# A change to a kernel

A Trainium2 kernel in raw Bass. Each change is traced through the code before it is run; then its result is given, and at the end why.

## The inputs

From the reference program:

~~~python
kernel_name = 'mk_cond_resid_d2_seqx_r4_9ea1a3'
_drawn_inputs = setup_inputs
def setup_inputs(seed: int=0):
    np.random.seed(seed)
    _w = jnp.asarray
    def _rec_inputs():
        import jax
        import jax.numpy as jnp
        _rk = jax.random.key(seed)
        x = -7.109e-05 + 0.9999 * jax.random.normal(jax.random.fold_in(_rk, 1), (8, 256, 1024), jnp.float32)
        _lenS = 256 - jax.random.randint(jax.random.fold_in(_rk, 7), (8,), 0, max(1, 256 // 4) + 1, jnp.int32)
        _lenS2 = 256 - jax.random.randint(jax.random.fold_in(_rk, 8), (8,), 0, max(1, 256 // 4) + 1, jnp.int32)
        itok_B_1_14 = jax.random.randint(jax.random.fold_in(_rk, 11), (8,), 1, 15, jnp.int32)
        itok_B_0_7 = jax.random.randint(jax.random.fold_in(_rk, 12), (8,), 0, 8, jnp.int32)
        return (x, itok_B_1_14, itok_B_0_7)
    x, itok_B_1_14, itok_B_0_7 = _rec_inputs()
    def _L0_cond_setup():
        import jax, jax.numpy as jnp
        import numpy as np
        B, S, D_IN = (8, 512, 1024)
        A, D_OUT = (16, 1024)
        key = jax.random.key(seed)
        k1, k2, k3 = jax.random.split(key, 3)
        x = jax.random.normal(k1, (B, S, D_IN), dtype=jnp.float32)
        weight = jax.random.normal(k2, (A, D_OUT, D_IN), dtype=jnp.float32) * 0.02
        adapter_ids = jax.random.randint(k3, (B,), 0, A, dtype=jnp.int64)
        return {'x': x, 'weight': weight, 'adapter_ids': adapter_ids}
    _L0_cond_all = _L0_cond_setup()
    _L0_cond_in = {k: v for k, v in _L0_cond_all.items() if k in ('weight',)}
    del _L0_cond_all
    def _L1_cond_setup():
        import jax, jax.numpy as jnp
        import numpy as np
        TOP_K = 2
        LANG_BIAS = 5.0
        SCALING = 32.0 / 16.0
        LANGUAGE_PAD_ID = -1
        key = jax.random.key(seed)
        ks = jax.random.split(key, 6)
        B, T, D, O, E, R = (4, 512, 1024, 1024, 8, 16)
        x = jax.random.normal(ks[0], (B, T, D), dtype=jnp.float32)
        language_ids = jax.random.randint(ks[1], (B,), 0, E).astype(jnp.int64)
        W = jax.random.normal(ks[2], (O, D), dtype=jnp.float32) * (1.0 / np.sqrt(D))
        Wr = jax.random.normal(ks[3], (E, D), dtype=jnp.float32) * (1.0 / np.sqrt(D))
        A = jax.random.normal(ks[4], (E, R, D), dtype=jnp.float32) * (1.0 / np.sqrt(D))
        Bm = jax.random.normal(ks[5], (O, R), dtype=jnp.float32) * 0.0
        Bm = jnp.broadcast_to(Bm, (E, O, R)) + jax.random.normal(ks[5], (E, O, R), dtype=jnp.float32) * 0.02
        return {'x': x, 'language_ids': language_ids, 'W': W, 'Wr': Wr, 'A': A, 'B': Bm}
    _L1_cond_all = _L1_cond_setup()
    _L1_cond_in = {k: v for k, v in _L1_cond_all.items() if k in ('W', 'Wr', 'A', 'B')}
    del _L1_cond_all
    return {'x': x, 'itok_B_1_14': itok_B_1_14, 'itok_B_0_7': itok_B_0_7, 'L0_cond_weight': _L0_cond_in['weight'], 'L1_cond_W': _L1_cond_in['W'], 'L1_cond_Wr': _L1_cond_in['Wr'], 'L1_cond_A': _L1_cond_in['A'], 'L1_cond_B': _L1_cond_in['B']}
def setup_inputs(seed=0):
    import zlib
    import numpy as np
    out = dict(_drawn_inputs(seed))
    spreads = {}
    factors = {'L1_cond_Wr': 2.95}
    for name, (base, spread) in spreads.items():
        noise = np.random.default_rng([zlib.crc32(name.encode()), seed]).standard_normal(out[name].shape)
        drawn = base * np.exp(spread * noise) if base else spread * noise
        out[name] = jnp.asarray(drawn.astype(out[name].dtype))
    for name, factor in factors.items():
        out[name] = (out[name] * factor).astype(out[name].dtype)
    return out
~~~

## The kernel

This version passes the check below. Parts that the changes do not touch are left out, as marked.

~~~python
from contextlib import ExitStack
import concourse.bass as bass
from concourse import mybir
F32 = mybir.dt.float32
F32R = mybir.dt.float32r
BF16 = mybir.dt.bfloat16
I32 = mybir.dt.int32
U32 = mybir.dt.uint32
ALU = mybir.AluOpType
ACT = mybir.ActivationFunctionType
P = 128
NB = 8
TOK = 256
D = 1024
K = D // P
OT = D // P
NE = 8
R = 16
ER = NE * R
NT = TOK // P
LANG_BIAS = 5.0
OUT_N = [256, 384, 384]
ROW = D + ER + NE
TURN = OUT_N[0]
AR = ER + NE
H = ROW // 2
Q = H // 2
KC = K // 2
HK = KC * P
RING = 6
XP = 4
COLD = 8
WARM = 6
ASIS = 2
STEPS = 9
B11, B21, B22, T1, T2, T3, T4 = range(7)
B12 = T4
PLAIN = 1
A11, A12, A22 = range(3)
S2, S3, S1, S4 = range(4)
A21 = S4
CD, CX, CC, CB = 0, 2, 4, 6
PRODUCTS = ["P1", "P2", "P6", "P7", "P4", "P5", "P3"]
SNAPS = ["s1", "u2", "u3", "p5"]
def diagonal(k):
    at = (ROW - TURN + k * P) if k * P < TURN else (AR + k * P - TURN)
    if at + P <= H:
        return [(0, at, 0, P)]
    if at >= H:
        return [(1, at - H, 0, P)]
    return [(0, at, 0, H - at), (1, 0, H - at, P - H + at)]
def build(nc, xT, adapter_ids, lang_ids, w_adapt, w_res, b_lora, out):
    with ExitStack() as ctx:
        def sb(name, shape, dt=F32):
            return ctx.enter_context(nc.sbuf_tensor(name, shape, dt))
# ... lines 56 to 59 left out
        def sem(name):
            return ctx.enter_context(nc.semaphore(name))
        w_at, w_hl, w_raw = [], [], []
# ... lines 63 to 72 left out
        x_hl, s_hl = sb_two("x_hl", [P, K, 2, TOK], F32R, "s_hl", [P, 4, 2, KC, P], F32R)
        x_raw = sb("x_raw", [P, K, TOK])
        y_hl = sb("y_hl", [P, 3, 2, KC, P], F32R)
        out_sb = sb("out_sb", [P, NT, ROW])
        ident = sb("ident", [P, P])
# ... lines 78 to 92 left out
        ps = ctx.enter_context(nc.psum_tensor("ps", [P, 8, 512], F32))
# ... lines 94 to 96 left out
        first_in = [sem(f"first_in{i}") for i in range(2)]
        early_in = [sem(f"early_in{i}") for i in range(2 * OT - RING)]
        w_in = [sem(f"w_in{k}") for k in range(K)]
        t_in = [sem(f"t_in{k}") for k in range(KC)]
        t4_in = [sem(f"t4_in{k}") for k in range(KC)]
        b_in = sem("b_in")
        zeros_set = sem("zeros_set")
        consts = sem("consts")
        bias_done = sem("bias_done")
        w_diag = sem("w_diag")
        t_diag = sem("t_diag")
        t4_diag = sem("t4_diag")
        w_high = sem("w_high")
        w_split = sem("w_split")
        b_high = sem("b_high")
        b_split = sem("b_split")
        t_sum = sem("t_sum")
        t4_sum = sem("t4_sum")
        t_high = [sem(f"t_high{i}") for i in range(4)]
        t_split = [sem(f"t_split{i}") for i in range(4)]
        x_high = sem("x_high")
# ... lines 118 to 120 left out
        half_done = sem("half_done")
        y_part = sem("y_part")
        y_sum = sem("y_sum")
        y_high = sem("y_high")
        y_split = sem("y_split")
        a21_high = sem("a21_high")
        a21_split = sem("a21_split")
        plain_done = sem("plain_done")
        s_sum = sem("s_sum")
        s_high = sem("s_high")
        s_split = sem("s_split")
# ... lines 132 to 144 left out
        def products_by(b, name, run):
            return (b - PLAIN) * 14 + PRODUCTS.index(name) * 2 + run + 1
        def snaps_by(b, name, run):
            return (b - PLAIN) * 8 + SNAPS.index(name) * 2 + run + 1
        def wait_evac(engine, b, piece):
            if 0 <= b < PLAIN:
                engine.wait_ge(evac_plain, b * 8 + piece + 1)
            elif b >= PLAIN:
                engine.wait_ge(evac, (b - PLAIN) * 8 + piece + 1)
        def banks(b):
            return [at + run for at in ((CC, CX, CD, CB) if b < PLAIN else (CD, CB, CC, CX)) for run in range(2)]
        def wait_bank(engine, b, bank):
            if b >= 0:
                wait_evac(engine, b, banks(b).index(bank))
        def stage1_bank(o):
            return (CD, CD + 1, CB, CB + 1)[o % 4]
        def h_bank(b, t):
            return banks(b)[4 * t]
        def result(b, piece):
            skip = AR if piece % 4 == 0 else 0
            return banks(b)[piece], slice(skip, Q), piece // 4, slice((piece % 4) * Q + skip, (piece % 4 + 1) * Q)
        def ring(b, m):
            return m if b == 0 else RING + (b - 1) * 2 * OT + m
        def half_row(b, m, tensors, early):
            if b == 0 and m >= RING:
                return early[(m - RING) // 4][:, (m - RING) % 4]
            return tensors[:, ring(b, m) % RING]
        def plain_operand(k, side):
            return ((B11, B12) if k < KC else (B21, B22))[side]
        def y_of(side, t):
            return x_raw[:, side * KC:(side + 1) * KC, t * P:(t + 1) * P]
        S_AT = {S1: (1, 1), S2: (0, 0), S3: (0, 1), S4: (1, 0)}
        block = ctx.enter_context(nc.Block())
        @block.sync
        def _(sp):
            def adapter(b):
                return sp.value_load(adapter_ids[0:1, bass.ds(b, 1)], min_val=0, max_val=w_adapt.shape[0] - 1)
            def load_x(b):
                if b - 1 < PLAIN:
                    sp.wait_ge(a21_split, b)
                else:
                    sp.wait_ge(s_split, (b - PLAIN) * 4)
                for i in range(XP):
                    ks = slice(i * K // XP, (i + 1) * K // XP)
                    sp.dma_start(x_raw[:, ks, :], xT[b, :, ks, :]).then_inc(x_in[i], 16)
            def load_a(b, a_id, m):
                g = ring(b, m)
# ... lines 192 to 201 left out
            def load_half(to, k, side, landed):
                if side == 0:
                    sp.dma_start(to, w_res[k, :, TURN:TURN + H]).then_inc(landed, 16)
                else:
                    sp.dma_start(to[:, 0:ROW - TURN - H], w_res[k, :, TURN + H:ROW]).then_inc(landed, 16)
                    sp.dma_start(to[:, ROW - TURN - H:H], w_res[k, :, 0:TURN]).then_inc(landed, 16)
            def load_w(k):
                for side in range(2):
                    load_half(w_raw[plain_operand(k, side)][:, k % KC, 1, :], k, side, w_in[k])
            def load_t(k):
                load_half(w_raw[T1][:, k, 1, :], k, 1, t_in[k])
                load_half(w_raw[T3][:, k, 1, :], k + KC, 1, t_in[k])
                load_half(w_raw[T2][:, k, 1, :], k, 0, t_in[k])
            def load_t4(k):
                sp.wait_ge(plain_done, PLAIN * 4)
                load_half(w_raw[T4][:, k, 1, :], k + KC, 0, t4_in[k])
            def load_b():
                sp.dma_start(b_raw[:, 1, 0:D - TURN], b_lora[:, TURN:D]).then_inc(b_in, 16)
                sp.dma_start(b_raw[:, 1, D - TURN:D], b_lora[:, 0:TURN]).then_inc(b_in, 16)
            def store(b, t, part):
                rows = slice(t * P, (t + 1) * P)
                if part == 0:
                    wait_evac(sp, b, 4 * t + 3)
                    sp.dma_start(out[b, rows, TURN:D], out_sb[:, t, AR:AR + D - TURN]).then_inc(stored[t], 16)
                else:
                    sp.dma_start(out[b, rows, 0:TURN], out_sb[:, t, ROW - TURN:ROW]).then_inc(stored[t], 16)
# ... lines 228 to 241 left out
            load_b()
            for m in range(RING):
                load_a(1, a_id, m)
            sp.wait_ge(half_done, 2 * OT)
            load_t(0)
            load_t(1)
            load_x(1)
            load_t(2)
            load_t(3)
            a_next = adapter(2)
            for b in range(1, NB):
                for m in range(RING, 2 * OT):
                    load_a(b, a_id, m)
                    at = m - RING
                    if at in (0, 2, 4, 6):
                        store(b - 1, at // 4, at // 2 % 2)
                    elif b == PLAIN and at // 2 < KC:
                        load_t4(at // 2)
                if b + 1 < NB:
                    a_id = a_next
                    for m in range(RING):
# ... lines 263 to 272 left out
        def _(pool):
            iota_be = out_sb[:, 1, 0:NB * NE]
            nc.gpsimd.memset(ident[:], 0.0).then_inc(consts, 1)
            pool.wait_ge(consts, 1)
            nc.gpsimd.affine_select(out=ident[:], in_=ident[:], compare_op=ALU.not_equal, fill=1.0, base=0,
                                    pattern=[[-1, P]], channel_multiplier=1).then_inc(consts, 1)
            nc.gpsimd.iota(iota8[:], pattern=[[1, NE]], base=0, channel_multiplier=0,
                           allow_small_or_imprecise_dtypes=True).then_inc(consts, 1)
            nc.gpsimd.iota(iota_be, pattern=[[0, NB], [1, NE]], base=0, channel_multiplier=0,
                           allow_small_or_imprecise_dtypes=True).then_inc(consts, 1)
            pool.wait_ge(consts, 4)
            def add_identity(op, k, side, done):
                for s, at, first, n in diagonal(k):
                    if s == side:
                        to = w_raw[op][:, k % KC, 1, at:at + n]
                        nc.gpsimd.tensor_tensor(to, to, ident[:, first:first + n], ALU.add).then_inc(done, 1)
            T_DIAG = [sum(s == 1 for j in (k, k + KC) for s, *_ in diagonal(j)) + sum(s == 0 for s, *_ in diagonal(k))
                      for k in range(KC)]
            T4_DIAG = [sum(s == 0 for s, *_ in diagonal(k + KC)) for k in range(KC)]
            def sum_t(k):
                t1, t2, t3 = (w_raw[op][:, k, 1, :] for op in (T1, T2, T3))
                pool.wait_ge(t_diag, sum(T_DIAG[:k + 1]))
                nc.gpsimd.tensor_tensor(t3, t3, t1, ALU.subtract).then_inc(t_sum, 1)
                pool.wait_ge(t_sum, 3 * k + 1)
                nc.gpsimd.tensor_tensor(t1, t1, t2, ALU.subtract).then_inc(t_sum, 1)
                pool.wait_ge(t_sum, 3 * k + 2)
                nc.gpsimd.tensor_tensor(t2, t3, t2, ALU.add).then_inc(t_sum, 1)
            def sum_t4(k):
                pool.wait_ge(t4_diag, sum(T4_DIAG[:k + 1]))
                pool.wait_ge(t_sum, 3 * k + 3)
                t4 = w_raw[T4][:, k, 1, :]
                nc.gpsimd.tensor_tensor(t4, t4, w_raw[T2][:, k, 1, :], ALU.subtract).then_inc(t4_sum, 1)
            for k in range(K):
                pool.wait_ge(w_in[k], 48)
                for side in range(2):
                    add_identity(plain_operand(k, side), k, side, w_diag)
            for k in range(KC):
                pool.wait_ge(t_in[k], 80)
                add_identity(T1, k, 1, t_diag)
                add_identity(T3, k + KC, 1, t_diag)
                add_identity(T2, k, 0, t_diag)
                sum_t(k)
            for k in range(KC):
                pool.wait_ge(t4_in[k], 16)
                add_identity(T4, k + KC, 0, t4_diag)
                sum_t4(k)
        @block.scalar
        def _(act):
            def high_x(b, i):
                act.wait_ge(x_in[i], 16 * b + 16)
                if b > 0 and b - 1 < PLAIN:
                    act.wait_ge(half_done, b * 2 * OT)
                    if i == A21:
                        act.wait_ge(plain_done, (b - 1) * 4 + 3)
                elif b > 0:
                    act.wait_ge(product, products_by(b - 1, {S2: "P6", S3: "P7", S1: "P5", S4: "P3"}[i], 1))
                ks = slice(i * K // XP, (i + 1) * K // XP)
                nc.scalar.copy(x_hl[:, ks, 0, :], x_raw[:, ks, :]).then_inc(x_high, 1)
            def high_a(b, m):
                if b == 0 and m >= RING:
                    act.wait_ge(early_in[m - RING], 16)
                else:
                    g = ring(b, m)
                    act.wait_ge(a_in[g % RING], 16 * (g // RING + (0 if g % RING == 0 else 1)))
                nc.scalar.copy(half_row(b, m, a_hl, early_hl)[:, 0, :],
                               half_row(b, m, a_raw, early_raw)[:, 1, :]).then_inc(a_high, 1)
            def high_y(b, o):
                act.wait_ge(y_sum, b * OT + o + 1)
                if o < KC:
                    nc.scalar.copy(y_hl[:, A11, 0, o, :], x_raw[:, o, 0:P]).then_inc(y_high, 1)
                else:
                    nc.scalar.copy(y_hl[:, A12:A22 + 1, 0, o - KC, :],
                                   x_raw[:, o, :].rearrange("p (t n) -> p t n", t=NT)).then_inc(y_high, 1)
            def high_w(k):
                act.wait_ge(w_in[k], 48)
                act.wait_ge(w_diag, sum(len(diagonal(j)) for j in range(k + 1)))
                for side in range(2):
                    op = plain_operand(k, side)
                    nc.scalar.copy(w_hl[op][:, k % KC, 0, :], w_raw[op][:, k % KC, 1, :]).then_inc(w_high, 1)
            def high_b():
                act.wait_ge(b_in, 32)
                nc.scalar.copy(b_hl[:, 0, :], b_raw[:, 1, :]).then_inc(b_high, 1)
            def high_t(op, k):
                if op == T4:
                    act.wait_ge(t4_sum, k + 1)
                else:
                    act.wait_ge(t_sum, 3 * k + 3)
                nc.scalar.copy(w_hl[op][:, k, 0, :], w_raw[op][:, k, 1, :]).then_inc(t_high[op - T1], 1)
            def high_a21(b):
                act.wait_ge(half_done, (b + 1) * 2 * OT)
                act.wait_ge(y_sum, (b + 1) * OT)
                nc.scalar.copy(s_hl[:, A21, 0], y_of(0, 1)).then_inc(a21_high, 1)
            def high_s(b, s):
                act.wait_ge(s_sum, (b - PLAIN) * 4 + {S1: 1, S3: 2, S2: 3, S4: 4}[s])
                nc.scalar.copy(s_hl[:, s, 0], y_of(*S_AT[s])).then_inc(s_high, 1)
            def snapshot(b, name, run):
                after, bank, t, col = {"s1": ("P1", CX, 0, 0), "u2": ("P6", CX, 0, H),
                                       "u3": ("P7", CX, 1, 0), "p5": ("P5", CB, 1, H)}[name]
                act.wait_ge(product, products_by(b, after, run))
                act.wait_ge(stored[t], 32 * b)
                col += run * Q
                nc.scalar.copy(out_sb[:, t, col:col + Q], ps[:, bank + run, 0:Q]).then_inc(snap, 1)
            def weight_of_second(b, t):
                act.wait_ge(step, STEPS * (b * NT + t) + 2)
                nc.scalar.activation(e2[:], top[:, 0:1], ACT.Exp, bias=top[:, 1:2],
                                     scale=-1.0).then_inc(exp_done, 1)
            def high_hgT(b, t):
                act.wait_ge(hgT_done, b * NT + t + 1)
                nc.scalar.copy(hgT_hl[:, t, 0, :], ps[:, h_bank(b, t), Q:Q + P]).then_inc(hgT_high, 1)
            def plain_result(b, piece):
                bank, cols, t, to = result(b, piece)
                if b > 0:
                    act.wait_ge(stored[t], 32 * b)
                act.wait_ge(lora_done, b * 8 + piece + 1)
                nc.scalar.copy(out_sb[:, t, to], ps[:, bank, cols]).then_inc(evac_plain, 1)
            def stage1(b):
                for o in range(OT):
                    if b == 0:
                        for m in (2 * o + RING + 2, 2 * o + RING + 3):
                            if m < 2 * OT:
                                high_a(b, m)
                        high_y(b, o)
                        if o >= 2:
                            high_w(o - 2)
                        continue
                    m = 2 * o + 4
                    if RING <= m < 2 * OT:
                        high_a(b, m)
                    high_y(b, o)
                    if RING <= m < 2 * OT:
                        high_a(b, m + 1)
                    if b == PLAIN:
                        high_t(T3 if o < KC else T2, o % KC)
                        if o >= KC:
                            high_t(T4, o - KC)
            def stage2_plain(b):
                high_a21(b)
                if b == 0:
                    for k in range(OT - 2, K):
                        high_w(k)
                    high_b()
                weight_of_second(b, 0)
                for m in range(RING):
                    high_a(b + 1, m)
                high_x(b + 1, 0)
                weight_of_second(b, 1)
                high_hgT(b, 0)
                for i in range(1, XP):
                    high_x(b + 1, i)
                for piece in range(4):
                    plain_result(b, piece)
                high_hgT(b, 1)
                for piece in range(4, 8):
                    plain_result(b, piece)
            def stage2(b):
                more = b + 1 < NB
                snapshot(b, "s1", 0)
# ... lines 430 to 470 left out
                high_a(0, m)
            for b in range(NB):
                stage1(b)
                if b < PLAIN:
                    stage2_plain(b)
                else:
                    stage2(b)
        @block.vector
        def _(dve):
            def low(to, raw, high):
                return nc.vector.tensor_tensor(to, raw, high.bitcast(F32), ALU.subtract)
            def low_x(b, i):
                ks = slice(i * K // XP, (i + 1) * K // XP)
                dve.wait_ge(x_high, b * XP + i + 1)
                low(x_hl[:, ks, 1, :], x_raw[:, ks, :], x_hl[:, ks, 0, :]).then_inc(x_split, 1)
            def low_a(b, m):
                dve.wait_ge(a_high, b * 2 * OT + m + 1 - ASIS)
                hl = half_row(b, m, a_hl, early_hl)
                low(hl[:, 1, :], half_row(b, m, a_raw, early_raw)[:, 1, :], hl[:, 0, :]).then_inc(a_split, 1)
# ... lines 490 to 500 left out
            def low_y(b, o):
                dve.wait_ge(y_high, b * OT + o + 1)
                if o < KC:
                    low(y_hl[:, A11, 1, o, :], x_raw[:, o, 0:P], y_hl[:, A11, 0, o, :]).then_inc(y_split, 1)
                else:
                    low(y_hl[:, A12:A22 + 1, 1, o - KC, :], x_raw[:, o, :].rearrange("p (t n) -> p t n", t=NT),
                        y_hl[:, A12:A22 + 1, 0, o - KC, :]).then_inc(y_split, 1)
            def low_w(k):
                for side in range(2):
                    op = plain_operand(k, side)
                    dve.wait_ge(w_high, 2 * k + side + 1)
                    low(w_hl[op][:, k % KC, 1, :], w_raw[op][:, k % KC, 1, :],
                        w_hl[op][:, k % KC, 0, :]).then_inc(w_split, 1)
            def low_b():
                dve.wait_ge(b_high, 1)
                low(b_hl[:, 1, :], b_raw[:, 1, :], b_hl[:, 0, :]).then_inc(b_split, 1)
            def low_t(op, k):
                dve.wait_ge(t_high[op - T1], k + 1)
                if op == T2:
                    dve.wait_ge(t4_sum, k + 1)
                low(w_hl[op][:, k, 1, :], w_raw[op][:, k, 1, :], w_hl[op][:, k, 0, :]).then_inc(t_split[op - T1], 1)
            def low_a21(b):
                dve.wait_ge(a21_high, b + 1)
                low(s_hl[:, A21, 1], y_of(0, 1), s_hl[:, A21, 0]).then_inc(a21_split, 1)
            def sums_of_y(b):
                a11, a12, a21, a22 = y_of(0, 0), y_of(1, 0), y_of(0, 1), y_of(1, 1)
                n = (b - PLAIN) * 4
                dve.wait_ge(y_split, (b + 1) * OT)
                nc.vector.tensor_tensor(a22, a21, a22, ALU.add).then_inc(s_sum, 1)
                dve.wait_ge(s_sum, n + 1)
                nc.vector.tensor_tensor(a21, a11, a21, ALU.subtract).then_inc(s_sum, 1)
                dve.wait_ge(s_sum, n + 2)
                nc.vector.tensor_tensor(a11, a22, a11, ALU.subtract).then_inc(s_sum, 1)
                dve.wait_ge(s_sum, n + 3)
                nc.vector.tensor_tensor(a12, a12, a11, ALU.subtract).then_inc(s_sum, 1)
            def low_s(b, s):
                dve.wait_ge(s_high, (b - PLAIN) * 4 + s + 1)
                low(s_hl[:, s, 1], y_of(*S_AT[s]), s_hl[:, s, 0]).then_inc(s_split, 1)
            def gates(b, t):
                base = STEPS * (b * NT + t)
                bank = h_bank(b, t)
                if b < PLAIN:
                    dve.wait_ge(plain_done, b * 4 + 1 + t)
                    h = ps[:, bank, 0:AR]
                else:
                    name, before = (("s1", "P2"), ("u3", "P4"))[t]
                    dve.wait_ge(snap, snaps_by(b, name, 0))
                    dve.wait_ge(product, products_by(b, before, 0))
                    h = out_sb[:, t, 0:AR]
                    nc.vector.tensor_tensor(h, ps[:, bank, 0:AR], h, ALU.add).then_inc(hg_sum, 1)
                    dve.wait_ge(hg_sum, (b - PLAIN) * NT + t + 1)
                nc.vector.tensor_tensor(logits[:], h[:, ER:AR], bias[:, b * NE:(b + 1) * NE],
# ... lines 553 to 579 left out
            def low_hgT(b, t):
                dve.wait_ge(hgT_high, b * NT + t + 1)
                low(hgT_hl[:, t, 1, :], ps[:, h_bank(b, t), Q:Q + P], hgT_hl[:, t, 0, :]).then_inc(hgT_split, 1)
# ... lines 583 to 597 left out
            def stage1(b):
                for o in range(OT):
                    if b == 0:
                        for m in (2 * o + RING + 2, 2 * o + RING + 3):
                            if m < 2 * OT:
                                low_a(b, m)
                    sum_y(b, o)
                    if b > 0:
                        for m in (2 * o + 4, 2 * o + 5):
                            if RING <= m < 2 * OT:
                                low_a(b, m)
                    low_y(b, o)
                    if b == 0 and o == 2:
                        language_bias()
                    if b == 0 and o >= 2:
                        low_w(o - 2)
                    if b == PLAIN:
                        low_t(T3 if o < KC else T2, o % KC)
            def stage2_plain(b):
                if b == 0:
                    for k in range(OT - 2, K):
                        low_w(k)
                low_a21(b)
                if b == 0:
                    low_b()
                gates(b, 0)
                for m in range(RING):
                    low_a(b + 1, m)
                low_x(b + 1, 0)
                gates(b, 1)
                low_hgT(b, 0)
                for i in range(1, XP):
                    low_x(b + 1, i)
                low_hgT(b, 1)
            def stage2(b):
                more = b + 1 < NB
                sums_of_y(b)
                for s in (S2, S3, S1, S4):
                    low_s(b, s)
                if b == PLAIN:
                    for k in range(KC):
                        low_t(T4, k)
                gates(b, 0)
                if b == PLAIN:
                    for k in range(KC):
                        low_t(T1, k)
                if more:
                    for m in range(4):
                        low_a(b + 1, m)
                low_hgT(b, 0)
                if more:
                    low_x(b + 1, S2)
                    low_x(b + 1, S3)
                gates(b, 1)
                if more:
                    low_a(b + 1, 4)
                    low_a(b + 1, 5)
                    low_x(b + 1, S1)
                low_hgT(b, 1)
                finish(b, 0)
                if more:
                    low_x(b + 1, S4)
                for piece in range(1, 8):
                    finish(b, piece)
# ... lines 662 to 668 left out
                low_a(0, m)
            for b in range(NB):
                stage1(b)
                if b < PLAIN:
                    stage2_plain(b)
                else:
                    stage2(b)
        @block.tensor
        def _(pe):
# ... lines 678 to 714 left out
            def plain(k, y, into, sides, start, stop):
                for i, (yy, h) in enumerate(((y[:, 0, k % KC, :], 0), (y[:, 0, k % KC, :], 1), (y[:, 1, k % KC, :], 0))):
                    for bank, side in zip(into, sides):
                        op = plain_operand(k, side)
                        for run in range(2):
                            last = nc.tensor.matmul(ps[:, bank + run, 0:Q], yy,
                                                    w_hl[op][:, k % KC, h, run * Q:(run + 1) * Q],
                                                    start=(start and i == 0), stop=(stop and i == 2))
                return last
            def turn(b, t):
                pe.wait_ge(hg_done, b * NT + t + 1)
                nc.tensor.matmul(ps[:, h_bank(b, t), Q:Q + P], out_sb[:, t, 0:ER], ident[:], start=False, stop=True,
                                 is_transpose=True, skip_group_check=True).then_inc(hgT_done, 1)
            def lora(b, t):
                pe.wait_ge(hgT_split, b * NT + t + 1)
                if b == 0:
                    pe.wait_ge(b_split, 1)
                for piece in range(4 * t, 4 * t + 4):
                    if b >= PLAIN and piece in (6, 7):
                        pe.wait_ge(snap, snaps_by(b, "u3", piece - 6))
                    bank, cols, _, to = result(b, piece)
                    at = slice(to.start - AR, to.stop - AR)
                    for i, (g, h) in enumerate(((0, 0), (0, 1), (1, 0))):
                        last = nc.tensor.matmul(ps[:, bank, cols], hgT_hl[:, t, g, :], b_hl[:, h, at],
                                                start=False, stop=(i == 2), skip_group_check=True)
                    last.then_inc(lora_done, 1)
            def stage2_plain(b):
                wait_bank(pe, b - 1, CX + 1)
                for k in range(K):
                    pe.wait_ge(y_split, b * OT + k + 1)
                    if b == 0:
                        pe.wait_ge(w_split, 2 * k + 2)
                    last = plain(k, y_hl[:, A11 if k < KC else A12], (CC, CX), (0, 1), k == 0, k == K - 1)
                last.then_inc(plain_done, 1)
                pe.wait_ge(a21_split, b + 1)
                for side, bank in ((0, CD), (1, CB)):
                    for k in range(K):
                        y = s_hl[:, A21] if k < KC else y_hl[:, A22]
                        last = plain(k, y, (bank,), (side,), k == 0, k == K - 1)
                        if side == 1 and k == 1:
                            turn(b, 0)
                        if side == 1 and k == KC - 1:
                            last.then_inc(plain_done, 1)
                        if side == 1 and k == KC:
                            lora(b, 0)
                        if side == 1 and k == K - 2:
                            turn(b, 1)
                    last.then_inc(plain_done, 1)
                lora(b, 1)
            def multiply(y, op, bank, run, start):
                for k in range(KC):
                    for i, (yl, h) in enumerate(((0, 0), (0, 1), (1, 0))):
                        last = nc.tensor.matmul(ps[:, bank + run, 0:Q], y[:, yl, k, :],
                                                w_hl[op][:, k, h, run * Q:(run + 1) * Q],
                                                start=(start and k == 0 and i == 0), stop=(k == KC - 1 and i == 2),
                                                skip_group_check=True)
                last.then_inc(product, 1)
            def stage2(b):
                n = (b - PLAIN) * 4
                pe.wait_ge(y_split, b * OT + KC)
                for run in range(2):
                    wait_bank(pe, b - 1, CX + run)
                    multiply(y_hl[:, A11], B11, CX, run, True)
                pe.wait_ge(y_split, (b + 1) * OT)
# ... lines 779 to 815 left out
                nc.tensor.matmul(ps[:, CX, :], zeros[:, 0:P], zeros, start=True, stop=True)
            for b in range(NB):
                stage1(b)
                if b < PLAIN:
                    stage2_plain(b)
                else:
                    stage2(b)
def kernel(x, itok_B_1_14, itok_B_0_7, L0_cond_weight, L1_cond_W, L1_cond_Wr, L1_cond_A, L1_cond_B):
# ... lines 824 to 830 left out
    WT = W.T
# ... lines 832 to 844 left out
    aps = [nc.dram_tensor(name, a.shape, mybir.dt.from_np(a.dtype), kind="ExternalInput").ap()
           for name, a in arrays.items()]
    out = nc.dram_tensor("out", (NB, TOK, D), F32, kind="ExternalOutput").ap()
# ... lines 848 to 851 left out
~~~

## The check

Each version is built for the chip and then run in the instruction-level simulator with its race detector on. The run must end, and the outputs must be finite and agree with the reference within bounds. A version can fail by a data race, a semaphore race, a deadlock, NaN or inf, wrong values, a read of memory that it has not written, or a refusal by the build. The simulator fills memory that was never written with NaN and refuses most reads of bytes that still belong to an earlier tile. The race detector takes semaphore waits and drains, with what follows from them, as order. Queue order serves between TensorE's matmuls and transposes, except in the row-tile case below; on another engine it does not order a compute instruction's write after an earlier compute instruction's read, whatever the distance. It also counts as data races, when nothing orders them, two engines on one PSUM bank and 32-partition quadrant, reads included; two matmuls from different row tiles of one tiling mode into one bank and quadrant; and two Pool instructions in which different Q7 cores both read or both write the same 16 partitions, the cores being counted from each operand's start partition. A wait on an engine's compute instruction covers its earlier compute instructions. Most reads of SBUF or PSUM bytes last written under another tensor's name are refused, padding included.

## Change 1, to the kernel above

~~~diff
--- before.py
+++ after.py
@@ -97,21 +97,16 @@
         first_in = [sem(f"first_in{i}") for i in range(2)]
         early_in = [sem(f"early_in{i}") for i in range(2 * OT - RING)]
         w_in = [sem(f"w_in{k}") for k in range(K)]
-        t_in = [sem(f"t_in{k}") for k in range(KC)]
-        t4_in = [sem(f"t4_in{k}") for k in range(KC)]
         b_in = sem("b_in")
         zeros_set = sem("zeros_set")
         consts = sem("consts")
         bias_done = sem("bias_done")
         w_diag = sem("w_diag")
-        t_diag = sem("t_diag")
-        t4_diag = sem("t4_diag")
         w_high = sem("w_high")
         w_split = sem("w_split")
         b_high = sem("b_high")
         b_split = sem("b_split")
-        t_sum = sem("t_sum")
-        t4_sum = sem("t4_sum")
+        t_sum = [sem(f"t_sum{i}") for i in range(4)]
         t_high = [sem(f"t_high{i}") for i in range(4)]
         t_split = [sem(f"t_split{i}") for i in range(4)]
         x_high = sem("x_high")
@@ -125,7 +120,9 @@
         y_split = sem("y_split")
         a21_high = sem("a21_high")
         a21_split = sem("a21_split")
-        plain_done = sem("plain_done")
+        b12_used = sem("b12_used")
+        a21_used = sem("a21_used")
+        h_done = sem("h_done")
         s_sum = sem("s_sum")
         s_high = sem("s_high")
         s_split = sem("s_split")
@@ -152,7 +149,7 @@
             elif b >= PLAIN:
                 engine.wait_ge(evac, (b - PLAIN) * 8 + piece + 1)
         def banks(b):
-            return [at + run for at in ((CC, CX, CD, CB) if b < PLAIN else (CD, CB, CC, CX)) for run in range(2)]
+            return [at + run for at in ((CC, CX, CB, CD) if b < PLAIN else (CD, CB, CC, CX)) for run in range(2)]
         def wait_bank(engine, b, bank):
             if b >= 0:
                 wait_evac(engine, b, banks(b).index(bank))
@@ -173,6 +170,12 @@
             return ((B11, B12) if k < KC else (B21, B22))[side]
         def y_of(side, t):
             return x_raw[:, side * KC:(side + 1) * KC, t * P:(t + 1) * P]
+        def diagonals(k):
+            return sum(len(diagonal(j)) for j in range(k + 1))
+        def splits(k):
+            return k + 1 if k < KC else 2 * (k + 1) - KC
+        def half_of(op, h):
+            return 1 - h if op == T4 else h
         S_AT = {S1: (1, 1), S2: (0, 0), S3: (0, 1), S4: (1, 0)}
         block = ctx.enter_context(nc.Block())
         @block.sync
@@ -180,8 +183,9 @@
             def adapter(b):
                 return sp.value_load(adapter_ids[0:1, bass.ds(b, 1)], min_val=0, max_val=w_adapt.shape[0] - 1)
             def load_x(b):
-                if b - 1 < PLAIN:
-                    sp.wait_ge(a21_split, b)
+                if b == 1:
+                    sp.wait_ge(a21_split, 1)
+                    sp.wait_ge(b12_used, 1)
                 else:
                     sp.wait_ge(s_split, (b - PLAIN) * 4)
                 for i in range(XP):
@@ -208,13 +212,6 @@
             def load_w(k):
                 for side in range(2):
                     load_half(w_raw[plain_operand(k, side)][:, k % KC, 1, :], k, side, w_in[k])
-            def load_t(k):
-                load_half(w_raw[T1][:, k, 1, :], k, 1, t_in[k])
-                load_half(w_raw[T3][:, k, 1, :], k + KC, 1, t_in[k])
-                load_half(w_raw[T2][:, k, 1, :], k, 0, t_in[k])
-            def load_t4(k):
-                sp.wait_ge(plain_done, PLAIN * 4)
-                load_half(w_raw[T4][:, k, 1, :], k + KC, 0, t4_in[k])
             def load_b():
                 sp.dma_start(b_raw[:, 1, 0:D - TURN], b_lora[:, TURN:D]).then_inc(b_in, 16)
                 sp.dma_start(b_raw[:, 1, D - TURN:D], b_lora[:, 0:TURN]).then_inc(b_in, 16)
@@ -242,12 +239,7 @@
             load_b()
             for m in range(RING):
                 load_a(1, a_id, m)
-            sp.wait_ge(half_done, 2 * OT)
-            load_t(0)
-            load_t(1)
             load_x(1)
-            load_t(2)
-            load_t(3)
             a_next = adapter(2)
             for b in range(1, NB):
                 for m in range(RING, 2 * OT):
@@ -255,8 +247,6 @@
                     at = m - RING
                     if at in (0, 2, 4, 6):
                         store(b - 1, at // 4, at // 2 % 2)
-                    elif b == PLAIN and at // 2 < KC:
-                        load_t4(at // 2)
                 if b + 1 < NB:
                     a_id = a_next
                     for m in range(RING):
@@ -281,49 +271,19 @@
             nc.gpsimd.iota(iota_be, pattern=[[0, NB], [1, NE]], base=0, channel_multiplier=0,
                            allow_small_or_imprecise_dtypes=True).then_inc(consts, 1)
             pool.wait_ge(consts, 4)
-            def add_identity(op, k, side, done):
-                for s, at, first, n in diagonal(k):
-                    if s == side:
-                        to = w_raw[op][:, k % KC, 1, at:at + n]
-                        nc.gpsimd.tensor_tensor(to, to, ident[:, first:first + n], ALU.add).then_inc(done, 1)
-            T_DIAG = [sum(s == 1 for j in (k, k + KC) for s, *_ in diagonal(j)) + sum(s == 0 for s, *_ in diagonal(k))
-                      for k in range(KC)]
-            T4_DIAG = [sum(s == 0 for s, *_ in diagonal(k + KC)) for k in range(KC)]
-            def sum_t(k):
-                t1, t2, t3 = (w_raw[op][:, k, 1, :] for op in (T1, T2, T3))
-                pool.wait_ge(t_diag, sum(T_DIAG[:k + 1]))
-                nc.gpsimd.tensor_tensor(t3, t3, t1, ALU.subtract).then_inc(t_sum, 1)
-                pool.wait_ge(t_sum, 3 * k + 1)
-                nc.gpsimd.tensor_tensor(t1, t1, t2, ALU.subtract).then_inc(t_sum, 1)
-                pool.wait_ge(t_sum, 3 * k + 2)
-                nc.gpsimd.tensor_tensor(t2, t3, t2, ALU.add).then_inc(t_sum, 1)
-            def sum_t4(k):
-                pool.wait_ge(t4_diag, sum(T4_DIAG[:k + 1]))
-                pool.wait_ge(t_sum, 3 * k + 3)
-                t4 = w_raw[T4][:, k, 1, :]
-                nc.gpsimd.tensor_tensor(t4, t4, w_raw[T2][:, k, 1, :], ALU.subtract).then_inc(t4_sum, 1)
             for k in range(K):
                 pool.wait_ge(w_in[k], 48)
-                for side in range(2):
-                    add_identity(plain_operand(k, side), k, side, w_diag)
-            for k in range(KC):
-                pool.wait_ge(t_in[k], 80)
-                add_identity(T1, k, 1, t_diag)
-                add_identity(T3, k + KC, 1, t_diag)
-                add_identity(T2, k, 0, t_diag)
-                sum_t(k)
-            for k in range(KC):
-                pool.wait_ge(t4_in[k], 16)
-                add_identity(T4, k + KC, 0, t4_diag)
-                sum_t4(k)
+                for side, at, first, n in diagonal(k):
+                    to = w_raw[plain_operand(k, side)][:, k % KC, 1, at:at + n]
+                    nc.gpsimd.tensor_tensor(to, to, ident[:, first:first + n], ALU.add).then_inc(w_diag, 1)
         @block.scalar
         def _(act):
             def high_x(b, i):
                 act.wait_ge(x_in[i], 16 * b + 16)
-                if b > 0 and b - 1 < PLAIN:
+                if b == 1:
                     act.wait_ge(half_done, b * 2 * OT)
                     if i == A21:
-                        act.wait_ge(plain_done, (b - 1) * 4 + 3)
+                        act.wait_ge(a21_used, 1)
                 elif b > 0:
                     act.wait_ge(product, products_by(b - 1, {S2: "P6", S3: "P7", S1: "P5", S4: "P3"}[i], 1))
                 ks = slice(i * K // XP, (i + 1) * K // XP)
@@ -345,19 +305,20 @@
                                    x_raw[:, o, :].rearrange("p (t n) -> p t n", t=NT)).then_inc(y_high, 1)
             def high_w(k):
                 act.wait_ge(w_in[k], 48)
-                act.wait_ge(w_diag, sum(len(diagonal(j)) for j in range(k + 1)))
-                for side in range(2):
-                    op = plain_operand(k, side)
+                act.wait_ge(w_diag, diagonals(k))
+                for op in ((B11,) if k < KC else (B21, B22)):
                     nc.scalar.copy(w_hl[op][:, k % KC, 0, :], w_raw[op][:, k % KC, 1, :]).then_inc(w_high, 1)
             def high_b():
                 act.wait_ge(b_in, 32)
                 nc.scalar.copy(b_hl[:, 0, :], b_raw[:, 1, :]).then_inc(b_high, 1)
             def high_t(op, k):
+                act.wait_ge(t_sum[op - T1], k + 1)
                 if op == T4:
-                    act.wait_ge(t4_sum, k + 1)
-                else:
-                    act.wait_ge(t_sum, 3 * k + 3)
-                nc.scalar.copy(w_hl[op][:, k, 0, :], w_raw[op][:, k, 1, :]).then_inc(t_high[op - T1], 1)
+                    act.wait_ge(b12_used, 1)
+                    act.wait_ge(t_sum[T1 - T1], k + 1)
+                    act.wait_ge(t_sum[T3 - T1], k + 1)
+                nc.scalar.copy(w_hl[op][:, k, half_of(op, 0), :],
+                               w_raw[op][:, k, half_of(op, 1), :]).then_inc(t_high[op - T1], 1)
             def high_a21(b):
                 act.wait_ge(half_done, (b + 1) * 2 * OT)
                 act.wait_ge(y_sum, (b + 1) * OT)
@@ -405,25 +366,24 @@
                         high_t(T3 if o < KC else T2, o % KC)
                         if o >= KC:
                             high_t(T4, o - KC)
-            def stage2_plain(b):
-                high_a21(b)
-                if b == 0:
-                    for k in range(OT - 2, K):
-                        high_w(k)
-                    high_b()
-                weight_of_second(b, 0)
+            def stage2_first():
+                high_a21(0)
+                for k in range(OT - 2, K):
+                    high_w(k)
+                high_b()
+                for i in range(XP - 1):
+                    high_x(1, i)
                 for m in range(RING):
-                    high_a(b + 1, m)
-                high_x(b + 1, 0)
-                weight_of_second(b, 1)
-                high_hgT(b, 0)
-                for i in range(1, XP):
-                    high_x(b + 1, i)
-                for piece in range(4):
-                    plain_result(b, piece)
-                high_hgT(b, 1)
-                for piece in range(4, 8):
-                    plain_result(b, piece)
+                    high_a(1, m)
+                high_x(1, XP - 1)
+                weight_of_second(0, 0)
+                high_hgT(0, 0)
+                weight_of_second(0, 1)
+                for piece in range(2):
+                    plain_result(0, piece)
+                high_hgT(0, 1)
+                for piece in range(2, 8):
+                    plain_result(0, piece)
             def stage2(b):
                 more = b + 1 < NB
                 snapshot(b, "s1", 0)
@@ -471,8 +431,8 @@
                 high_a(0, m)
             for b in range(NB):
                 stage1(b)
-                if b < PLAIN:
-                    stage2_plain(b)
+                if b == 0:
+                    stage2_first()
                 else:
                     stage2(b)
         @block.vector
@@ -506,19 +466,43 @@
                     low(y_hl[:, A12:A22 + 1, 1, o - KC, :], x_raw[:, o, :].rearrange("p (t n) -> p t n", t=NT),
                         y_hl[:, A12:A22 + 1, 0, o - KC, :]).then_inc(y_split, 1)
             def low_w(k):
-                for side in range(2):
-                    op = plain_operand(k, side)
-                    dve.wait_ge(w_high, 2 * k + side + 1)
+                for op in ((B11,) if k < KC else (B21, B22)):
+                    dve.wait_ge(w_high, splits(k) - (op == B21))
+                    if op == B11:
+                        dve.wait_ge(t_sum[T1 - T1], k + 1)
+                    elif op == B21:
+                        dve.wait_ge(t_sum[T4 - T1], k - KC + 1)
+                    else:
+                        dve.wait_ge(t_sum[T2 - T1], k - KC + 1)
+                        dve.wait_ge(t_sum[T3 - T1], k - KC + 1)
                     low(w_hl[op][:, k % KC, 1, :], w_raw[op][:, k % KC, 1, :],
                         w_hl[op][:, k % KC, 0, :]).then_inc(w_split, 1)
+            def sum_t1(k):
+                dve.wait_ge(half_done, RING + min(k + 2, 4))
+                dve.wait_ge(w_diag, diagonals(k))
+                nc.vector.tensor_tensor(w_raw[T1][:, k, 1, :], w_raw[B12][:, k, 1, :], w_raw[B11][:, k, 1, :],
+                                        ALU.subtract).then_inc(t_sum[T1 - T1], 1)
+            def sums_t(k):
+                dve.wait_ge(half_done, 2 * OT)
+                dve.wait_ge(w_diag, diagonals(k + KC))
+                b12, b21, b22, t1, t2, t3 = (w_raw[op][:, k, 1, :] for op in (B12, B21, B22, T1, T2, T3))
+                nc.vector.tensor_tensor(t3, b22, b12, ALU.subtract).then_inc(t_sum[T3 - T1], 1)
+                dve.wait_ge(t_sum[T1 - T1], k + 1)
+                nc.vector.tensor_tensor(t2, b22, t1, ALU.subtract).then_inc(t_sum[T2 - T1], 1)
+                dve.wait_ge(t_sum[T2 - T1], k + 1)
+                nc.vector.tensor_tensor(w_raw[T4][:, k, half_of(T4, 1), :], b21, t2,
+                                        ALU.subtract).then_inc(t_sum[T4 - T1], 1)
             def low_b():
                 dve.wait_ge(b_high, 1)
                 low(b_hl[:, 1, :], b_raw[:, 1, :], b_hl[:, 0, :]).then_inc(b_split, 1)
             def low_t(op, k):
                 dve.wait_ge(t_high[op - T1], k + 1)
+                if op == T1:
+                    dve.wait_ge(t_sum[T2 - T1], k + 1)
                 if op == T2:
-                    dve.wait_ge(t4_sum, k + 1)
-                low(w_hl[op][:, k, 1, :], w_raw[op][:, k, 1, :], w_hl[op][:, k, 0, :]).then_inc(t_split[op - T1], 1)
+                    dve.wait_ge(t_sum[T4 - T1], k + 1)
+                low(w_hl[op][:, k, half_of(op, 1), :], w_raw[op][:, k, half_of(op, 1), :],
+                    w_hl[op][:, k, half_of(op, 0), :]).then_inc(t_split[op - T1], 1)
             def low_a21(b):
                 dve.wait_ge(a21_high, b + 1)
                 low(s_hl[:, A21, 1], y_of(0, 1), s_hl[:, A21, 0]).then_inc(a21_split, 1)
@@ -540,7 +524,7 @@
                 base = STEPS * (b * NT + t)
                 bank = h_bank(b, t)
                 if b < PLAIN:
-                    dve.wait_ge(plain_done, b * 4 + 1 + t)
+                    dve.wait_ge(h_done, t + 1)
                     h = ps[:, bank, 0:AR]
                 else:
                     name, before = (("s1", "P2"), ("u3", "P4"))[t]
@@ -609,26 +593,31 @@
                     low_y(b, o)
                     if b == 0 and o == 2:
                         language_bias()
-                    if b == 0 and o >= 2:
-                        low_w(o - 2)
+                    if b == 0 and o >= KC - 1 and o < 2 * KC - 1:
+                        sum_t1(o - KC + 1)
+                        low_w(o - KC + 1)
                     if b == PLAIN:
                         low_t(T3 if o < KC else T2, o % KC)
-            def stage2_plain(b):
-                if b == 0:
-                    for k in range(OT - 2, K):
-                        low_w(k)
-                low_a21(b)
-                if b == 0:
-                    low_b()
-                gates(b, 0)
-                for m in range(RING):
-                    low_a(b + 1, m)
-                low_x(b + 1, 0)
-                gates(b, 1)
-                low_hgT(b, 0)
-                for i in range(1, XP):
-                    low_x(b + 1, i)
-                low_hgT(b, 1)
+            def stage2_first():
+                sums_t(0)
+                low_w(KC)
+                low_a21(0)
+                for k in range(1, KC):
+                    sums_t(k)
+                    low_w(k + KC)
+                low_b()
+                for i in range(XP - 1):
+                    low_x(1, i)
+                gates(0, 0)
+                low_a(1, 0)
+                low_a(1, 1)
+                low_hgT(0, 0)
+                gates(0, 1)
+                low_x(1, XP - 1)
+                low_a(1, 2)
+                low_hgT(0, 1)
+                for m in range(3, RING):
+                    low_a(1, m)
             def stage2(b):
                 more = b + 1 < NB
                 sums_of_y(b)
@@ -669,8 +658,8 @@
                 low_a(0, m)
             for b in range(NB):
                 stage1(b)
-                if b < PLAIN:
-                    stage2_plain(b)
+                if b == 0:
+                    stage2_first()
                 else:
                     stage2(b)
         @block.tensor
@@ -738,34 +727,43 @@
                         last = nc.tensor.matmul(ps[:, bank, cols], hgT_hl[:, t, g, :], b_hl[:, h, at],
                                                 start=False, stop=(i == 2), skip_group_check=True)
                     last.then_inc(lora_done, 1)
-            def stage2_plain(b):
-                wait_bank(pe, b - 1, CX + 1)
-                for k in range(K):
-                    pe.wait_ge(y_split, b * OT + k + 1)
-                    if b == 0:
-                        pe.wait_ge(w_split, 2 * k + 2)
-                    last = plain(k, y_hl[:, A11 if k < KC else A12], (CC, CX), (0, 1), k == 0, k == K - 1)
-                last.then_inc(plain_done, 1)
-                pe.wait_ge(a21_split, b + 1)
-                for side, bank in ((0, CD), (1, CB)):
-                    for k in range(K):
-                        y = s_hl[:, A21] if k < KC else y_hl[:, A22]
-                        last = plain(k, y, (bank,), (side,), k == 0, k == K - 1)
-                        if side == 1 and k == 1:
-                            turn(b, 0)
-                        if side == 1 and k == KC - 1:
-                            last.then_inc(plain_done, 1)
-                        if side == 1 and k == KC:
-                            lora(b, 0)
-                        if side == 1 and k == K - 2:
-                            turn(b, 1)
-                    last.then_inc(plain_done, 1)
-                lora(b, 1)
+            def stage2_first():
+                for k in range(KC):
+                    pe.wait_ge(y_split, k + 1)
+                    pe.wait_ge(w_split, splits(k))
+                    plain(k, y_hl[:, A11], (CC,), (0,), k == 0, False)
+                    for t, bank in ((0, CX), (1, CD)):
+                        for run in range(2):
+                            last = nc.tensor.matmul(ps[:, bank + run, 0:Q], x_raw[:, k, t * P:(t + 1) * P],
+                                                    w_raw[B12][:, k, 1, run * Q:(run + 1) * Q],
+                                                    start=(k == 0), stop=False)
+                last.then_inc(b12_used, 1)
+                pe.wait_ge(a21_split, 1)
+                pe.wait_ge(y_sum, OT)
+                for k in range(KC):
+                    last = plain(k, s_hl[:, A21], (CB,), (0,), k == 0, False)
+                last.then_inc(a21_used, 1)
+                for k in range(KC, K):
+                    pe.wait_ge(y_split, k + 1)
+                    pe.wait_ge(w_split, splits(k))
+                    last = plain(k, y_hl[:, A12], (CC, CX), (0, 1), False, k == K - 1)
+                last.then_inc(h_done, 1)
+                for k in range(KC, K):
+                    last = plain(k, y_hl[:, A22], (CB,), (0,), False, k == K - 1)
+                last.then_inc(h_done, 1)
+                for k in range(KC, K):
+                    plain(k, y_hl[:, A22], (CD,), (1,), False, k == K - 1)
+                    if k == KC:
+                        turn(0, 0)
+                    elif k == K - 2:
+                        lora(0, 0)
+                        turn(0, 1)
+                lora(0, 1)
             def multiply(y, op, bank, run, start):
                 for k in range(KC):
                     for i, (yl, h) in enumerate(((0, 0), (0, 1), (1, 0))):
                         last = nc.tensor.matmul(ps[:, bank + run, 0:Q], y[:, yl, k, :],
-                                                w_hl[op][:, k, h, run * Q:(run + 1) * Q],
+                                                w_hl[op][:, k, half_of(op, h), run * Q:(run + 1) * Q],
                                                 start=(start and k == 0 and i == 0), stop=(k == KC - 1 and i == 2),
                                                 skip_group_check=True)
                 last.then_inc(product, 1)
@@ -816,8 +814,8 @@
                 nc.tensor.matmul(ps[:, CX, :], zeros[:, 0:P], zeros, start=True, stop=True)
             for b in range(NB):
                 stage1(b)
-                if b < PLAIN:
-                    stage2_plain(b)
+                if b == 0:
+                    stage2_first()
                 else:
                     stage2(b)
 def kernel(x, itok_B_1_14, itok_B_0_7, L0_cond_weight, L1_cond_W, L1_cond_Wr, L1_cond_A, L1_cond_B):
~~~

### Trace

1. Hunks in order.
 - Semaphores: `t_in`, `t4_in`, `t_diag`, `t4_diag`, `t4_sum`, `plain_done` go; `t_sum` becomes a list of 4; `b12_used`, `a21_used`, `h_done` come.
 - `banks(b)` for b=0: (CC, CX, CB, CD) instead of (CC, CX, CD, CB).
 - Helpers `diagonals`, `splits`, `half_of`.
 - SP: `load_x(1)` waits `a21_split` and `b12_used`; `load_t`/`load_t4` go, with the `half_done` 16 wait and the `plain_done` wait.
 - Pool: only the diagonals of the B operands.
 - ACT: `high_x`, `high_w` (no B12), `high_t`, `stage2_first`.
 - DVE: `low_w`, `sum_t1`, `sums_t`, `low_t`, `gates` on `h_done`, new order.
 - PE: `stage2_first` with fp32 products of `x_raw` and `w_raw[B12]` into CX and CD; `multiply` uses `half_of`.

2. Algebra of the T operands. Before: T3 = B22-B12, T1 = B12-B11, T2 = T3+B11, T4 = B21-T2. After: `t3 = b22 - b12`, T1 = B12-B11, `t2 = b22 - t1` = B22-B12+B11, T4 = B21-T2. The same four values.

3. Does T4 destroy B12, given `B12 = T4`? B12 raw is in half 1; T4 raw goes to `half_of(T4, 1)` = 0. No `high_w` writes half 0 of B12 now. `high_t(T4)` writes half 1 only after `b12_used` 1, `t_sum[T1]` k+1 and `t_sum[T3]` k+1, which are all the readers of B12. `multiply` reads h=0 from half 1 and h=1 from half 0, so high and low keep their roles. Closed.

4. Are raw operands consumed before `low_w` overwrites them? B11: `dve.wait_ge(t_sum[T1 - T1], k + 1)`. B21: `t_sum[T4]`. B22: `t_sum[T2]` and `t_sum[T3]`. Counts of `w_high`: k=0 gives 1, k=3 gives 4, k=4 gives 6 with B21 at 5, k=7 gives 12. ACT increments 4 + 8 = 12. These match `splits`.

5. `sum_t1` writes T1 while early halves may be live. Threshold RING+min(k+2,4): 8, 9, 10, 10. If a slot is 2*HK = 1024 elements, T1's half 1 for k=0 covers 580..1160 (slots 0 and 1, m=6,7, needs 8), k=1 covers 1740..2320 (needs 9), k=2 2900..3480 (needs 10), k=3 4060..4640 (slot 3 is m=9, needs 10). The aliasing itself is in left-out lines; the numbers fit it. `sums_t` waits 16, enough for the rest.

6. PSUM banks at the start of `stage2_first`. Stage 1 uses `(CD, CD + 1, CB, CB + 1)[o % 4]`: o=4 lands in bank 0 (CD), o=5 in bank 1, o=6 in bank 6, o=7 in bank 7. DVE's `sum_y(o)` is what follows each with `y_sum`. In the old code CX and CC were written first, and CD only after `pe.wait_ge(a21_split, b + 1)`. `low_a21` waits for `a21_high`, and `high_a21` waits `y_sum` 8, so every `sum_y` lay before the first CD write.
 The new loop writes, at k=0, `for t, bank in ((0, CX), (1, CD))` with `start=(k == 0)`, that is, for CD, banks 0 and 1. Do its waits cover the reads of o=4 and o=5?

7. The waits at k=0 are `pe.wait_ge(y_split, 1)` and `pe.wait_ge(w_split, 1)`. `y_split` 1 comes from `low_y(0, 0)`. `w_split` 1 comes from `low_w(0)`, which DVE issues at o = KC-1 = 3, after `sum_y(0,3)` and `low_y(0,3)`. Its own waits are `w_high` 1, `t_sum[T1]` 1, and through `sum_t1(0)` `half_done` 8 and `w_diag`. None of them needs `sum_y(0,4)` or `sum_y(0,5)`, which DVE issues in trips o=4 and o=5, later. With k=1, `w_split` 2 covers o=4; with k=2, `w_split` 3 covers o=5. Each comes after the k=0 writes.

8. Could PE's own progress through stage 1 supply the order? PE must have run all 16 halves. The last low part, `low_a(0, 15)`, is issued by DVE at 2*o+RING+3 = 15, o=3, before `sum_y(0,3)`. So operands for o=7 are ready with DVE still in trip 3. The reuse of bank 7 by o=7 needs the evacuation of o=3, `y_sum` 4. Reuse of banks 0, 1 and 6 needs `y_sum` 1, 2 and 3. Nothing in bank reuse needs o=4 evacuated. The PE body of stage1 and `sum_y` are left out; a wait there on `y_sum` 5 or 6 before stage 2 cannot be seen. `half_done` is incremented when matmuls end, which does not order DVE's later read before a PE write.

9. The consequence. PE's k=0 matmul with start overwrites columns 0:290 of banks 0 and 1, while `sum_y(0,4)` and `sum_y(0,5)` still have y^T blocks to read there. It is a write after read with no wait, and also two engines on one bank and quadrant. The Trainium skill's PSUM page says that TensorE writing a bank while VectorE reads it in the same quadrant raises a collision and that readers mostly get wrong data, so semaphores must guard by bank. The added `pe.wait_ge(y_sum, OT)` stands after this loop, before CB, too late for CD.

10. Bank CB: its first write follows `a21_split` 1 and `y_sum` 8. That one is closed. CC and CX are outside the stage-1 banks.

11. Reads of `x_raw` by PE for k<4: `y_split` k+1 covers `sum_y(k)`; `load_x(1)` waits `b12_used`, so the overwrite is ordered. fp32 operands in SBUF with fp32 PSUM output are an ordinary matmul. `w_diag` for B12 diagonals reaches PE through `low_w(k)`, which follows `sum_t1(k)`'s `diagonals(k)` wait.

12. Products: CC = A11·B11 + A12·B21, CX = A11·B12 + A12·B22, CB = A21·B11 + A22·B21, CD = A21·B12 + A22·B22. `banks(0)` places CB and CD as pieces 4..7. `h_bank(0,1)` = CB, complete at `h_done` 2. Values fit, apart from step 9.

13. Cycles. ACT's `high_x(1, i)` needs `x_in`, which needs `b12_used` and `a21_split`; PE and DVE reach both beforehand. `high_x(1, 3)` needs `a21_used`, before `h_done`. Gates, `exp_done`, `turn`, `high_hgT`, `low_hgT`, `lora` follow each other: ACT's two `plain_result` calls come after `weight_of_second(0, 1)`, so `gates(0, 1)` is not held. No cycle is found.

14. Weighing. The one fault is PE's first writes to CD and CD+1 after waits that reach only DVE's trip o=3, against reads in trips 4 and 5. The missing order holds whatever the timing, so the detector should report it in batch 0, before any value is compared. The reservation is the unprinted PE stage1. The forecast is a data race on PSUM banks 0 and 1.

Verdict before the run: it fails with a data race (chance of passing: 17 in 100).

### Result

The version failed with a data race.

~~~text
PsumBankConflict: PSUM bank conflict (core 0): PE WRITE(ps) and the earlier DVE READ(ps) both use PSUM bank 0, partitions 0-31, and nothing orders them: the earlier instruction is DVE instruction #32 and engine PE is only synchronized with DVE instructions through #31.
Prior Instruction I-1996 : DVE TensorTensor wait:S[half_done]>=10 out=[dt.float32@x_raw_set+1024:[[2048, 128], [1, 256]]] in=[dt.float32@ps_set:[[4096, 128], [1, 256]], dt.float32@x_raw_set+1024:[[2048, 128], [1, 256]]] op=AluOpType.add  update:S[y_sum]++1
Current Instruction I-3595 :  PE Matmult out=[dt.float32@ps_set:[[4096, 128], [1, 290]]] in=[dt.float32@w_raw6_55_set+580:[[4640, 128], [1, 290]], dt.float32@x_raw_set+128:[[2048, 128], [1, 128]]] start_tensor_calc=True stop_tensor_calc=False tile_size=(128, 128) tile_position=(0, 0) 
~~~

## Trying a fix

Steps 6 to 9 found it: I-3595, the `x_raw_set+128` product into bank 0, is the k=0 write to CD; DVE #32, waiting `half_done` 10, is trip o=4's sum. PE is ordered only through #31. `y_sum` 5 guards CD, 6 guards CD+1.

~~~diff
--- before.py
+++ after.py
@@ -733,4 +733,5 @@
                     pe.wait_ge(w_split, splits(k))
                     plain(k, y_hl[:, A11], (CC,), (0,), k == 0, False)
+                    pe.wait_ge(y_sum, KC + 2)
                     for t, bank in ((0, CX), (1, CD)):
                         for run in range(2):
~~~

`KC + 2` is 6, so the last stage-1 reads of banks 0 and 1 precede PE's first CD writes; CB already waits for 8. Sums 5 and 6 need stage-1 halves and earlier DVE and ACT work, none of it from PE's second stage, so no cycle is visible. The main risk is a second fault in the reused weight storage, the mixed fp32 and float32r accumulation or left-out waits, hidden until now. A pass is more likely. Chance of passing: 80 in 100.

The patched version passed the check.

The run confirms that the added wait leaves the check nothing to report; the patched version was not run on a chip. The patch cures the fault and keeps the change. It orders a little more than the fault asks: at k=0 the CX products stand behind the wait too, though `stage1_bank` never names CX; in the later trips the wait is already met. That no cycle arises rested partly on the left-out `sum_y`; the run bears it out.

## Why change 1 failed

The rule comes from the check's text and the PSUM page of the Trainium skill: two engines may not touch one bank and quadrant unordered. In the kernel before the change, stage 2 first wrote CD after `pe.wait_ge(a21_split, b + 1)`, which follows `high_a21`'s wait for all eight sums.

A chip could be harmed too: that page gives a collision error and wrong read data for overlapping accesses, and a matmul landing before the read would replace the sum.

The trace in hindsight. The forecast before the run was right, by the right cause. Steps 6 and 7 decided it, and they hold. Step 8 rested on the left-out PE `stage1`; the message settles its doubt, since it shows no wait there that reaches the read. Step 5 rested on unseen aliasing; the patched version reports no fault there under the simulator. Bank 1, named in step 9, is not in the message; the same waits leave `sum_y(0, 5)` uncovered in the failing version, and `y_sum` 6 covers it in the patched version.

To carry over. When a change brings the first write to a PSUM bank forward past a wait, list the last reads and writes of that bank, in the quadrants it writes, by the other engines and check that the waits before the new first write reach them, instead of counting on a wait later in the same routine.
